# Two transformer layers with latent and flow attention and mixture-of-experts feed-forward

A Trainium2 kernel in raw Bass, and a series of changes to it. Each change is traced through the code, then its result is given.

The kernel loads all weights once, folds some of them together, and then runs a hardware loop of `BATCH` trips, each taking one sequence of 1024 rows through two layers. The tensor engine does projections, transposes and expert matmuls into the eight PSUM banks; the scalar engine copies and activates; the vector engine does norms, routing, element-wise steps and the updates of `x_mid`; gpsimd builds constants and takes a share of the products; the sync engine issues the DMAs. In the second layer the steps of the flow attention are spread over the 32 expert units of the same loop, and each pair of units ends in an `expert_add` into `x_mid`. The loop is ordered by hand with semaphores whose targets grow by a fixed count per trip, including waits of an engine on its own earlier instructions.

## The inputs

The reference program's inputs, by name, type and shape:

~~~text
L0_attn_h_t: float32 [8, 1024, 128]
L0_attn_W_DQ: float32 [128, 32]
L0_attn_b_DQ: float32 [32]
L0_attn_W_UQ: float32 [32, 1024]
L0_attn_b_UQ: float32 [1024]
L0_attn_W_DKV: float32 [128, 32]
L0_attn_b_DKV: float32 [32]
L0_attn_W_UK: float32 [32, 1024]
L0_attn_b_UK: float32 [1024]
L0_attn_W_UV: float32 [32, 1024]
L0_attn_b_UV: float32 [1024]
L0_attn_W_QR: float32 [32, 256]
L0_attn_b_QR: float32 [256]
L0_attn_W_KR: float32 [128, 32]
L0_attn_b_KR: float32 [32]
L0_attn_W_O: float32 [1024, 128]
L0_attn_b_O: float32 [128]
L0_ffn_router_w: float32 [8, 128]
L0_ffn_w_gate: float32 [8, 256, 128]
L0_ffn_w_up: float32 [8, 256, 128]
L0_ffn_w_down: float32 [8, 128, 256]
L1_attn_qkv_w: float32 [384, 128]
L1_attn_qkv_b: float32 [384]
L1_attn_proj_w: float32 [128, 128]
L1_attn_proj_b: float32 [128]
L1_ffn_router_weight: float32 [8, 128]
L1_ffn_router_bias: float32 [8]
L1_ffn_gate_up_proj: float32 [8, 512, 128]
L1_ffn_gate_up_proj_bias: float32 [8, 512]
L1_ffn_down_proj: float32 [8, 128, 256]
L1_ffn_down_proj_bias: float32 [8, 128]
~~~

## The kernel

This version passes the check below. Parts that the changes do not touch are left out, as marked.

~~~python
from contextlib import ExitStack
import numpy as np
import concourse.bass as bass
from concourse import mybir
F32 = mybir.dt.float32
F32R = mybir.dt.float32r
ALU = mybir.AluOpType
ACT = mybir.ActivationFunctionType
X = mybir.AxisListType.X
P = 128
BATCH = 8
SEQ = 1024
NT = SEQ // P
D = 128
BANK = 512
HALVES = SEQ // BANK
LN_EPS = 1e-5
H0, DK, DC, DR = 8, 128, 32, 32
KD = DC + DR
SCALE = 1.0 / float(np.sqrt(DK + DR))
QUAD = P // DC
QUADS = H0 // QUAD
GROUPS = QUADS * NT
TILES = GROUPS * QUAD
STEPS = H0 + TILES
T_LAG = 2
INV_LAG = 1
VALUES_LAG = 3
SCALES_LAG = 7
SCALED_LAG = 8
OUTPUT_LAG = 9
ADDED_LAG = 10
ROUTER_STEP = 8
ROUTER_EXP_STEPS = (18, 20)
GATES_STEP = QUAD + NT * QUAD + 3
UNIT_STEP = STEPS + T_LAG
NORM_STATS = 8
NORM_VAR = 13
NORM_APPLY = 17
NEXT_TRANSPOSE = 14
H1, D1 = 16, 8
EPS1 = 1e-6
E, F = 8, 256
FH = F // P
UNITS = E * FH * HALVES
JITTER2 = 0.02
TOP_K = 4
ALPHA, LIMIT = 1.702, 7.0
MINUS_INF = -3.0e38
EARLY_UNITS = 4
FLOW_SIGMOID = 0
FLOW_SUMS = 4
FLOW_WEIGHTS = (3, 4, 5, 6, 7, 8)
FLOW_SUMS2 = 11
FLOW_CONSERVED = (10, 11, 12, 13)
FLOW_ALLOC = 14
FLOW_VALUES = 15
FLOW_KV = 19
FLOW_OUT = 22
FLOW_HEADS = 25
FLOW_PROJ = 28
PAIRS = UNITS // 2
DOWN_LAG = 2
H_SLOTS = 8
DVE_STEPS = 50
DVE_STEPS_BEFORE = 2
def step_of(t):
    return t + (t // (NT * QUAD) + 1) * QUAD
def use_of(w):
    quad, s = divmod(w, QUAD + NT * QUAD)
    if not 0 <= w < STEPS:
        return None, None
    return (quad * QUAD + s, None) if s < QUAD else (None, quad * NT * QUAD + s - QUAD)
def group_at(w, lag):
    t = use_of(w - lag)[1]
    return t // QUAD if t is not None and t % QUAD == QUAD - 1 else None
def unit(u):
    return 2 * (u // 4) + u % 2, (u // 2) % 2
def split_used(f):
    return 4 * (f // 2) + 2 + f % 2 + 1
class Signal:
    def __init__(self, sem, per, start):
        self.sem, self.per, self.start = sem, per, start
    def at(self, b, k):
        return k if b is None else b.times(self.per) + (self.start + k)
class Sequence:
    def __init__(self, engine, index):
        self.engine, self.index, self.products = engine, index, {}
    def times(self, n):
        if n not in self.products:
            self.products[n] = self.engine.snap(self.index * n)
        return self.products[n]
def two_layer_kernel(nc, ins, out):
    with ExitStack() as ctx:
        def sb(name, shape, dt=F32):
            return ctx.enter_context(nc.sbuf_tensor(name, shape, dt))
        def signal(name, per=0, start=0):
            return Signal(ctx.enter_context(nc.semaphore(name)), per, start)
# ... lines 99 to 127 left out
        def heads(x):
            return x.rearrange("p n (h d) -> p n h d", d=D1)
        def per_head(x):
            return x.rearrange("p (n h) -> p n h", n=NT).unsqueeze(3).to_broadcast([P, NT, H1, D1])
# ... lines 132 to 169 left out
        w_down = [sb(f"w_down{l}", [P, E * FH, D]) for l in range(2)]
        w_router = [sb(f"w_router{l}", [P, E]) for l in range(2)]
        b_router = sb("b_router", [P, E])
        b_gate = sb("b_gate", [P, E * FH])
        b_up = sb("b_up", [P, E * FH])
        b_rows = sb("b_rows", [DC + 1, D])
        w_qkv = sb("w_qkv", [P, 3 * D])
        b_qkv = sb("b_qkv", [P, 3 * D])
        w_proj = sb("w_proj", [P, D])
        take = [0]
        def prep(parts, *shape):
            n = int(np.prod(shape))
            v = room[0:parts, take[0]:take[0] + n]
            take[0] += n
            return v.rearrange("p (a b) -> p a b", a=shape[0]) if len(shape) > 1 else v
        uq_T = prep(P, H0, DC + 1)
        uk_T = prep(P, H0, DC)
# ... lines 187 to 194 left out
        ps = ctx.enter_context(nc.psum_tensor("ps", [P, 8, BANK], F32))
        def banks(a, n=2):
            return ps[:, a:a + n, :].rearrange("p a b -> p (a b)")
        weights_in = signal("weights_in")
        pool_consts = signal("pool_consts")
        prep_mm = signal("prep_mm")
        prep_sb = signal("prep_sb")
# ... lines 202 to 231 left out
        o_added = signal("o_added", GROUPS)
        x_high_ready = signal("x_high_ready", 2)
        x_low_ready = signal("x_low_ready", 2)
        w_high_ready = signal("w_high_ready", 2 * E * FH)
        w_low_ready = signal("w_low_ready", 2 * E * FH)
        logits_mm = signal("logits_mm", 2)
        shift_ready = signal("shift_ready", 3)
        r_exp_done = signal("r_exp_done", 3)
        gate_ready = signal("gate_ready", 2)
        gateT_mm = signal("gateT_mm", 1)
        gateT_ready = signal("gateT_ready", 1)
        gu_ready = signal("gu_ready", 2 * UNITS)
        gate_lim = signal("gate_lim", UNITS)
        tanh_done = signal("tanh_done", 2 * UNITS)
        gate_copied = signal("gate_copied", UNITS)
        up_copied = signal("up_copied", UNITS)
        g_free = signal("g_free", 2 * UNITS)
        h_ready = signal("h_ready", UNITS + UNITS // 2)
        h_odd = signal("h_odd", UNITS // 2)
        down_done = signal("down_done", 2 * PAIRS)
        y_added = signal("y_added", 2 * PAIRS, start=1)
        qkv_mm = signal("qkv_mm", NT)
        z_ready = signal("z_ready", NT)
        sig_tanh = signal("sig_tanh", 1)
        qk_ready = signal("qk_ready", 1)
        sums_mm = signal("sums_mm", 2)
        sums2_taken = signal("sums2_taken", 1)
        inv_flow_ready = signal("inv_flow_ready", 1)
        weighted_q = signal("weighted_q", 1)
        weighted_k = signal("weighted_k", 1)
        qnT_mm = signal("qnT_mm", 2)
        qnT_ready = signal("qnT_ready", 2)
        conserved_ready = signal("conserved_ready", 1)
        flow_act = signal("flow_act", 2)
        v_ready = signal("v_ready", 1)
        kv_mm = signal("kv_mm", 1)
        kv_ready = signal("kv_ready", 1)
        heads_mm = signal("heads_mm", 2)
        heads_ready = signal("heads_ready", 2)
        headsT_mm = signal("headsT_mm", 2)
        headsT_ready = signal("headsT_ready", 2)
        proj_mm = signal("proj_mm", 2)
        proj_added = signal("proj_added", 2)
        loads = [
            (uq_T, "UQ_T"), (uk_T, "UK_T"), (uv_T, "UV_T"), (wo_heads, "W_O"), (b_uv, "b_UV"), (dq_T, "DQ_T"),
            (b_dq1, "b_DQ1"), (q_rope, "Q_rope"), (w_k[:, :], "W_K"), (b_k[:, :], "b_K"), (w_dkv[:, :], "W_DKV"),
            (w_gate_up[0][:, :, :, :], "gate_up0"), (w_down[0][:, :, :], "down0"),
            (w_router[0][:, :], "router0"), (w_qkv[:, :], "W_QKV"), (w_proj[:, :], "W_PROJ"),
            (w_gate_up[1][:, :, :, :], "gate_up1"), (w_down[1][:, :, :], "down1"),
            (w_router[1][:, :], "router1"), (b_gate[:, :], "b_gate"), (b_up[:, :], "b_up"),
        ]
        rows = [(b_dkv, "b_DKV", DC), (b_o_in, "b_O", D), (b_qkv, "b_QKV", 3 * D),
                (b_router, "b_ROUTER", E)]
        ALL_WEIGHTS = 16 * (len(loads) + len(rows) + 2)
        block = ctx.enter_context(nc.Block())
        @block.sync
        def _(sp):
            for dst, name in loads:
                sp.dma_start(dst, ins[name]).then_inc(weights_in.sem, 16)
            for dst, name, n in rows:
                sp.dma_start(dst[:, 0:n], ins[name].partition_broadcast(P)).then_inc(weights_in.sem, 16)
            sp.wait_ge(pool_consts.sem, 2)
            sp.dma_start(b_rows[0:E, :], ins["b_down"]).then_inc(weights_in.sem, 16)
            sp.dma_start(b_rows[DC:DC + 1, :], ins["b_PROJ"].partition_broadcast(1)).then_inc(weights_in.sem, 16)
            sp.dma_start(x_in[:, :, :], ins["x"][0, :, :].rearrange("(n p) d -> p n d", p=P)
                         ).then_inc(x_loaded.sem, 16)
            sp.sem_inc(y_stored.sem, 1)
            with sp.Fori(0, BATCH) as index:
                b = Sequence(sp, index)
                sp.wait_ge(x_taken.sem, x_taken.at(b, 1))
                sp.dma_start(x_in[:, :, :], ins["x"][bass.ds(sp.snap((index + 1) % BATCH), 1), :, :].rearrange("a (n p) d -> p (a n) d", p=P)
                             ).then_inc(x_loaded.sem, 16)
                sp.wait_ge(proj_added.sem, proj_added.at(b, 2))
                sp.wait_ge(y_added.sem, y_added.at(b, 2 * PAIRS))
                sp.dma_start(out[bass.ds(index, 1), :, :].rearrange("a (n p) d -> p (a n) d", p=P), x_mid[:, :, :]
                             ).then_inc(y_stored.sem, 16)
            sp.wait_ge(y_stored.sem, y_stored.per * BATCH + 1)
        @block.gpsimd
        def _(pool):
            nc.gpsimd.memset(minus_half[:, :], -0.5).then_inc(pool_consts.sem, 1)
            nc.gpsimd.memset(b_rows[:, :], 0.0).then_inc(pool_consts.sem, 1)
            nc.gpsimd.memset(gate_wT[:, :], 1.0).then_inc(pool_consts.sem, 1)
            nc.gpsimd.memset(ident[:, :], 0.0).then_inc(pool_consts.sem, 1)
            nc.gpsimd.memset(ones_column[:, :], 1.0).then_inc(pool_consts.sem, 1)
            nc.gpsimd.memset(same_head[:, :, :], 1.0).then_inc(pool_consts.sem, 1)
            nc.gpsimd.memset(earlier[:, :, :], 1.0).then_inc(pool_consts.sem, 1)
            pool.wait_ge(pool_consts.sem, 7)
            nc.gpsimd.affine_select(out=ident[:, :], in_=ident[:, :], compare_op=ALU.not_equal, fill=1.0, base=0,
                                    pattern=[[-1, P]], channel_multiplier=1).then_inc(pool_consts.sem, 1)
            nc.gpsimd.affine_select(out=same_head[:, :, :], in_=same_head[:, :, :], compare_op=ALU.is_ge, fill=0.0,
                                    base=0, pattern=[[-D1, H1], [0, D1]], channel_multiplier=1
                                    ).then_inc(pool_consts.sem, 1)
            pool.wait_ge(pool_consts.sem, 9)
            nc.gpsimd.affine_select(out=same_head[:, :, :], in_=same_head[:, :, :], compare_op=ALU.is_ge, fill=0.0,
                                    base=D1 - 1, pattern=[[D1, H1], [0, D1]], channel_multiplier=-1
                                    ).then_inc(pool_consts.sem, 1)
            nc.gpsimd.affine_select(out=earlier[:, :, :], in_=earlier[:, :, :], compare_op=ALU.is_ge, fill=0.0,
                                    base=-1, pattern=[[1, E], [-1, E]], channel_multiplier=0
                                    ).then_inc(pool_consts.sem, 1)
            def inverse_deviation(b, k):
                pool.wait_ge(var_ready.sem, var_ready.at(b, k))
                nc.gpsimd.tensor_tensor(rstd[:, :], var_eps[:, :], minus_half[:, :], ALU.pow
                                        ).then_inc(rstd_ready.sem, 1)
            inverse_deviation(None, 1)
            with pool.Fori(0, BATCH) as index:
                b = Sequence(pool, index)
                inverse_deviation(b, 1)
                inverse_deviation(b, 2)
                for u in range(UNITS):
                    if u % 2 == 1:
                        pool.wait_ge(g_free.sem, g_free.at(b, UNITS + u + 1))
                        if u >= H_SLOTS:
                            pool.wait_ge(down_done.sem, down_done.at(b, PAIRS + (u - H_SLOTS) // 2 + 1))
                        nc.gpsimd.tensor_tensor(ffn_h[u % H_SLOTS], ffn_g[u % 4], ffn_u[u % 4], ALU.mult
                                                ).then_inc(h_odd.sem, 1)
                    if u == FLOW_WEIGHTS[4]:
                        pool.wait_ge(inv_flow_ready.sem, inv_flow_ready.at(b, 1))
                        nc.gpsimd.tensor_tensor(heads(weighted[:, :, D:2 * D]), heads(flow_k),
                                                per_head(inv_flow[:, 1, :]), ALU.mult).then_inc(weighted_k.sem, 1)
                    if u == FLOW_VALUES:
                        pool.wait_ge(flow_act.sem, flow_act.at(b, 2))
                        nc.gpsimd.tensor_tensor(heads(v_comp), heads(flow_v), per_head(source_exp), ALU.mult
                                                ).then_inc(v_ready.sem, 1)
        @block.scalar
        def _(act):
            act.wait_ge(weights_in.sem, ALL_WEIGHTS)
            for l in range(2):
                nc.scalar.mul(w_down[l][:, :, :], w_down[l][:, :, :], 0.5).then_inc(prep_act.sem, 1)
            def copy_xT(b, l, before, bank):
                for c in range(2):
                    act.wait_ge(normT_ready.sem, normT_ready.at(b, before + c + 1))
                    nc.scalar.copy(xT[l][:, c * BANK:(c + 1) * BANK], ps[:, bank + c, :]).then_inc(xT_ready.sem, 1)
            def router_exp(b, k):
                act.wait_ge(shift_ready.sem, shift_ready.at(b, k + 1))
                src = r_c if k == 1 else r_a
                nc.scalar.activation(r_exp[:, k % 2, :, :], src[:, :, :], ACT.Exp).then_inc(r_exp_done.sem, 1)
            def copy_gatesT(b):
                act.wait_ge(gateT_mm.sem, gateT_mm.at(b, 1))
                nc.scalar.copy(gate_wT[0:E, :], banks(4)[0:E, :]).then_inc(gateT_ready.sem, 1)
            def make_keys_high(b):
                act.wait_ge(k_proj.sem, k_proj.at(b, 1))
                nc.scalar.activation(probs[KD:P, 1, :].bitcast(F32R), banks(6)[KD:P, :], ACT.Identity,
                                     bias=b_k[KD:P, :])
                nc.scalar.activation(keys[0:KD, :], banks(6)[0:KD, :], ACT.Identity, bias=b_k[0:KD, :]
                                     ).then_inc(keys_high.sem, 1)
            copy_xT(None, 0, 0, 6)
            make_keys_high(None)
            with act.Fori(0, BATCH) as index:
                b = Sequence(act, index)
                def query_high(h):
                    act.wait_ge(q_proj.sem, q_proj.at(b, h + 1))
                    nc.scalar.activation(q_parts[:, h % QUAD, 0, :], banks(2 * (h % 2)), ACT.Identity,
                                         bias=b_q[:, h:h + 1]).then_inc(q_high.sem, 1)
                def split_high(l):
                    if l == 0:
                        act.wait_ge(scores_ready.sem, scores_ready.at(b, TILES - 2))
                    else:
                        act.wait_ge(xT_ready.sem, xT_ready.at(b, 2))
                    nc.scalar.copy(x_high, xT[l][:, :]).then_inc(x_high_ready.sem, 1)
                def split_weights_high(l, f):
                    if l == 1 or f >= 4:
                        used = (l * UNITS + split_used(f - 4)) if f >= 4 else split_used(E * FH + f - 4)
                        act.wait_ge(gu_ready.sem, gu_ready.at(b, used))
                    nc.scalar.copy(w_split[:, f % 4, 0, :], w_gate_up[l][:, f, :, :].rearrange("p a b -> p (a b)")
                                   ).then_inc(w_high_ready.sem, 1)
# ... lines 397 to 447 left out
                def copies(u):
# ... lines 449 to 454 left out
                    nc.scalar.activation(ffn_g[u % 4], ps[:, u % 2, :], ACT.Identity,
                                         bias=b_gate[:, f:f + 1]).then_inc(gate_copied.sem, 1)
                    nc.scalar.activation(ffn_u[u % 4], ps[:, 2 + u % 2, :], ACT.Identity,
                                         bias=b_up[:, f:f + 1]).then_inc(up_copied.sem, 1)
                for u in range(EARLY_UNITS):
                    copies(u)
# ... lines 461 to 492 left out
        def _(dve):
            dve.wait_ge(weights_in.sem, ALL_WEIGHTS)
            dve.wait_ge(prep_mm.sem, 1)
            for h in range(H0):
# ... lines 497 to 507 left out
            nc.vector.tensor_tensor(b_o[:, :], ps[:, 5, 0:D], b_o_in, ALU.add).then_inc(prep_sb.sem, 1)
            nc.vector.tensor_scalar(b_up[:, :], b_up[:, :], 1.0, None, ALU.add).then_inc(prep_sb.sem, 1)
            dve.wait_ge(prep_sb.sem, H0 + 5)
            b, count = None, [0]
            def link(ins, aggregates_next=False):
                count[0] += 1
                ins.then_inc(dve_step.sem, 1)
                dve.wait_ge(dve_step.sem, dve_step.at(b, count[0]))
                if aggregates_next:
                    nc.vector.memset(spare[:, 0:1], 0.0)
            def norm_stats(x, tiles):
                for n in tiles:
                    last = nc.vector.bn_stats(stats[:, n, :], x[:, n, :])
                return last
            def norm_variance():
                for n in range(NT):
                    last = nc.vector.bn_aggr(mean_var[:, n, :], stats[:, n, :])
                link(last)
                nc.vector.tensor_scalar(var_eps[:, :], mean_var[:, :, 1], LN_EPS, None, ALU.add
                                        ).then_inc(var_ready.sem, 1)
            def norm_apply(l, x, tiles):
                for n in tiles:
                    nc.vector.tensor_scalar(x_norm[l][:, n, :], x[:, n, :], mean_var[:, n, 0:1], rstd[:, n:n + 1],
                                            ALU.subtract, ALU.mult).then_inc(norm_ready.sem, 1)
            def make_keys():
                dve.wait_ge(keys_high.sem, keys_high.at(b, 1))
                nc.vector.scalar_tensor_tensor(keys[KD:P, :], banks(6)[KD:P, :], b_k[KD:P, :], probs[KD:P, 1, :],
                                               ALU.add, ALU.subtract).then_inc(keys_ready.sem, 1)
            nc.vector.memset(spare[:, 1:2], 0.0).then_inc(y_added.sem, 1)
            dve.wait_ge(x_loaded.sem, 16)
            link(norm_stats(x_in, range(NT)), aggregates_next=True)
# ... lines 539 to 543 left out
            with dve.Fori(0, BATCH) as index:
                b, count[0] = Sequence(dve, index), 0
                def wide(v):
                    return v.unsqueeze(2).to_broadcast([P, NT, E])
# ... lines 548 to 628 left out
                def expert_add(l, p):
                    e, c = divmod(p, 2)
                    dve.wait_ge(gate_ready.sem, gate_ready.at(b, l + 1))
                    dve.wait_ge(down_done.sem, down_done.at(b, l * PAIRS + p + 1))
                    if p >= 2:
                        dve.wait_ge(y_added.sem, y_added.at(b, l * PAIRS + p - 1))
                    for i in range(4):
                        n = 4 * c + i
                        last = nc.vector.scalar_tensor_tensor(
                            x_mid[:, n, :], ps[:, 4 + p % 2, i * D:(i + 1) * D], gate_w[:, n, e:e + 1],
                            x_mid[:, n, :], ALU.mult, ALU.add)
                    last.then_inc(y_added.sem, 1)
                route = route_two()
                def split_low(l):
                    dve.wait_ge(x_high_ready.sem, x_high_ready.at(b, l + 1))
                    nc.vector.tensor_tensor(x_low, xT[l][:, :], x_high.bitcast(F32), ALU.subtract
                                            ).then_inc(x_low_ready.sem, 1)
                def split_weights_low(l, f):
                    dve.wait_ge(w_high_ready.sem, w_high_ready.at(b, l * E * FH + f + 1))
                    nc.vector.tensor_tensor(w_split[:, f % 4, 1, :],
                                            w_gate_up[l][:, f, :, :].rearrange("p a b -> p (a b)"),
                                            w_split[:, f % 4, 0, :].bitcast(F32), ALU.subtract
                                            ).then_inc(w_low_ready.sem, 1)
# ... lines 652 to 748 left out
                split_weights_low(1, 1)
                expert_add(0, PAIRS - 1)
                for c in range(2):
                    dve.wait_ge(y_added.sem, y_added.at(b, PAIRS - 1 + c))
                    last = norm_stats(x_mid, range(4 * c, 4 * c + 4))
                link(last, aggregates_next=True)
# ... lines 755 to 767 left out
                def flow_products(x, total):
                    link(nc.vector.scalar_tensor_tensor(tmp, x, EPS1, total.unsqueeze(1).to_broadcast([P, NT, D]),
                                                        ALU.add, ALU.mult))
                def flow_sums(dst):
                    link(nc.vector.tensor_reduce(dst, tmp.rearrange("p n (h d) -> p (n h) d", d=D1), X, ALU.add))
                def flow_step(u):
# ... lines 774 to 783 left out
                    if u == FLOW_WEIGHTS[2]:
                        flow_products(flow_k, sums_eps[:, 0:D])
                    if u == FLOW_WEIGHTS[3]:
                        flow_sums(inv_flow[:, 1, :])
                    if u == FLOW_WEIGHTS[4]:
                        nc.vector.reciprocal(inv_flow[:, :, :], inv_flow[:, :, :]).then_inc(inv_flow_ready.sem, 1)
                        dve.wait_ge(inv_flow_ready.sem, inv_flow_ready.at(b, 1))
                    if u == FLOW_WEIGHTS[5]:
                        nc.vector.tensor_tensor(heads(weighted[:, :, 0:D]), heads(flow_q), per_head(inv_flow[:, 0, :]),
                                                ALU.mult).then_inc(weighted_q.sem, 1)
                    if u == FLOW_CONSERVED[0]:
                        dve.wait_ge(sums_mm.sem, sums_mm.at(b, 2))
                        nc.vector.tensor_scalar(sums_eps, ps[:, 7, 0:2 * D], EPS1, None, ALU.add
                                                ).then_inc(sums2_taken.sem, 1)
                        dve.wait_ge(sums2_taken.sem, sums2_taken.at(b, 1))
                        flow_products(flow_q, sums_eps[:, D:2 * D])
                    if u == FLOW_CONSERVED[1]:
                        flow_sums(conserved[:, 0, :])
                    if u == FLOW_CONSERVED[2]:
                        flow_products(flow_k, sums_eps[:, 0:D])
                    if u == FLOW_CONSERVED[3]:
                        flow_sums(conserved[:, 1, :])
                        link(nc.vector.tensor_scalar(conserved[:, :, :], conserved[:, :, :], EPS1, None, ALU.add))
                        nc.vector.tensor_scalar(conserved[:, 1, :], conserved[:, 1, :], 1.0, -1.0, ALU.min, ALU.max
                                                ).then_inc(conserved_ready.sem, 1)
                    if u == FLOW_VALUES:
                        dve.wait_ge(flow_act.sem, flow_act.at(b, 1))
                        link(nc.vector.tensor_scalar(sink_alloc, sink_alloc, 0.5, 0.5, ALU.mult, ALU.add))
                    if u == FLOW_KV - 1:
                        dve.wait_ge(kv_mm.sem, kv_mm.at(b, 1))
                        link(nc.vector.tensor_reduce(
                            source_inv[:, :], ps[:, 7, 0:NT * H1].rearrange("p (n h) -> p h n", n=NT), X, ALU.add))
                        nc.vector.reciprocal(source_inv[:, :], source_inv[:, :])
                        link(nc.vector.scalar_tensor_tensor(kv, ps[:, 6, 0:D], float(SEQ),
                                                            same_head[:, :, :].rearrange("p h d -> p (h d)"),
                                                            ALU.mult, ALU.mult))
                        nc.vector.tensor_tensor(kv.rearrange("p (h d) -> p h d", d=D1),
                                                kv.rearrange("p (h d) -> p h d", d=D1),
                                                source_inv[:, :].unsqueeze(2).to_broadcast([P, H1, D1]), ALU.mult
                                                ).then_inc(kv_ready.sem, 1)
                    if u == FLOW_OUT - 1:
                        for c in range(2):
                            dve.wait_ge(heads_mm.sem, heads_mm.at(b, c + 1))
                            half = slice(4 * c, 4 * c + 4)
                            nc.vector.tensor_tensor(heads(heads_out[:, half, :]),
                                                    ps[:, 6 + c, :].rearrange("p (n h d) -> p n h d", n=4, d=D1),
                                                    per_head(sink_alloc)[:, half, :, :], ALU.mult
                                                    ).then_inc(heads_ready.sem, 1)
                    if u == FLOW_PROJ - 1:
                        dve.wait_ge(y_added.sem, y_added.at(b, PAIRS + (u - 3) // 2 + 1))
                        for c in range(2):
                            dve.wait_ge(proj_mm.sem, proj_mm.at(b, c + 1))
                            nc.vector.tensor_tensor(
                                x_mid[:, 4 * c:4 * c + 4, :], x_mid[:, 4 * c:4 * c + 4, :],
                                ps[:, 6 + c, :].rearrange("p (n d) -> p n d", d=D), ALU.add
                            ).then_inc(proj_added.sem, 1)
                for u in range(UNITS):
                    if u % 2 == 1 and u // 2 + 3 < E * FH:
                        split_weights_low(1, u // 2 + 3)
                    dve.wait_ge(gate_copied.sem, gate_copied.at(b, u + 1))
                    nc.vector.tensor_scalar(ffn_g[u % 4], ffn_g[u % 4], LIMIT, None, ALU.min
                                            ).then_inc(gate_lim.sem, 1)
                    dve.wait_ge(up_copied.sem, up_copied.at(b, u + 1))
                    nc.vector.tensor_scalar(ffn_u[u % 4], ffn_u[u % 4], 1.0 + LIMIT, 1.0 - LIMIT,
                                            ALU.min, ALU.max)
                    dve.wait_ge(tanh_done.sem, tanh_done.at(b, UNITS + u + 1))
                    nc.vector.scalar_tensor_tensor(ffn_g[u % 4], ffn_t[:, u % 2, :], 1.0, ffn_g[u % 4],
                                                   ALU.add, ALU.mult).then_inc(g_free.sem, 1)
                    if u % 2 == 0:
                        dve.wait_ge(g_free.sem, g_free.at(b, UNITS + u + 1))
                        if u >= H_SLOTS:
                            dve.wait_ge(down_done.sem, down_done.at(b, PAIRS + (u - H_SLOTS) // 2 + 1))
                        nc.vector.tensor_tensor(ffn_h[u % H_SLOTS], ffn_g[u % 4], ffn_u[u % 4], ALU.mult
                                                ).then_inc(h_ready.sem, 1)
                    if u % 2 == 1 and u >= 3:
                        if u == FLOW_PROJ + 1:
                            dve.wait_ge(proj_added.sem, proj_added.at(b, 2))
                        expert_add(1, (u - 3) // 2)
                    flow_step(u)
                expert_add(1, PAIRS - 1)
                make_keys()
                assert count[0] == DVE_STEPS, count[0]
        @block.tensor
        def _(pe):
            pe.wait_ge(weights_in.sem, ALL_WEIGHTS)
            pe.wait_ge(pool_consts.sem, 11)
            for h in range(H0):
                mm = nc.tensor.matmul(ps[0:DC + 1, 0, h * DC:(h + 1) * DC], uq_T[:, h, :], uk_T[:, h, :],
                                      start=True, stop=True)
            mm.then_inc(prep_mm.sem, 1)
            for h in range(H0):
                nc.tensor.matmul(ps[DC * (h % QUAD):DC * (h % QUAD + 1), 4, (h // QUAD) * D:(h // QUAD + 1) * D],
                                 uv_T[:, h, :], wo_heads[:, h, :], start=True, stop=True)
            for h in range(H0):
                nc.tensor.matmul(ps[:, 5, 0:D], b_uv[:, h:h + 1].to_broadcast([P, P]), wo_heads[:, h, :],
                                 start=(h == 0), stop=(h == H0 - 1))
            pe.wait_ge(prep_sb.sem, H0)
            for h in range(H0):
                nc.tensor.matmul(ps[:, 1, h:h + 1], absorbed[:, h, :], b_dq1, start=True, stop=True)
            for c in range(2):
                last = nc.tensor.matmul(ps[:, 2 + c, :], dq_T,
                                        absorbed[0:DC, 4 * c:4 * c + 4, :].rearrange("p a b -> p (a b)"),
                                        start=True, stop=True)
            last.then_inc(prep_mm.sem, 1)
            pe.wait_ge(prep_sb.sem, H0 + 5)
            pe.wait_ge(prep_act.sem, 2)
            def transpose_norm(b, l, bank):
                for n in range(NT):
                    pe.wait_ge(norm_ready.sem, norm_ready.at(b, l * NT + n + 1))
                    mm = nc.tensor.transpose(ps[:, bank + n // 4, (n % 4) * P:(n % 4 + 1) * P], x_norm[l][:, n, :],
                                             ident[:, :])
                    if n % 4 == 3:
                        mm.then_inc(normT_ready.sem, 1)
            def key_projection(b, before):
                pe.wait_ge(xT_ready.sem, xT_ready.at(b, before + 2))
                for c in range(HALVES):
                    mm = nc.tensor.matmul(ps[:, 6 + c, :], w_k[:, :], xT[0][:, c * BANK:(c + 1) * BANK],
                                          start=True, stop=True)
                mm.then_inc(k_proj.sem, 1)
            def router(b, l, bank, column):
                for n in range(NT):
                    mm = nc.tensor.matmul(ps[:, bank, column + n * E:column + (n + 1) * E],
                                          xT[l][:, n * P:(n + 1) * P], w_router[l][:, :], start=True, stop=True)
                mm.then_inc(logits_mm.sem, 1)
            def gates_transpose(b):
                pe.wait_ge(gate_ready.sem, gate_ready.at(b, 2))
                for n in range(NT):
                    mm = nc.tensor.transpose(ps[0:E, 4 + n // 4, (n % 4) * P:(n % 4 + 1) * P], gate_w[:, n, :],
                                             ident[:, :])
                mm.then_inc(gateT_mm.sem, 1)
            def experts(b, l, beside):
                def gate_up(u):
                    f, c = unit(u)
                    if u >= 2:
                        if l == 0:
# ... lines 919 to 932 left out
                def down(p):
# ... lines 934 to 939 left out
                    if p >= 2:
                        pe.wait_ge(y_added.sem, y_added.at(b, l * PAIRS + p - 1))
                    for i in range(4):
                        for k in range(FH):
# ... lines 944 to 969 left out
            with pe.Fori(0, BATCH) as index:
# ... lines 971 to 1013 left out
                def output(g):
                    pe.wait_ge(u_scaled.sem, u_scaled.at(b, g + 1))
                    nc.tensor.matmul(ps[:, 6 + g % 2, 2 * P:3 * P], o_latent[:, g % 2, :], w_o[:, g // NT, :],
                                     start=True, stop=True).then_inc(o_ready.sem, 1)
                def queries(h):
                    for c in range(HALVES):
                        mm = nc.tensor.matmul(ps[:, 2 * (h % 2) + c, :], w_q[:, h, :],
                                              xT[0][:, c * BANK:(c + 1) * BANK], start=True, stop=True)
                    mm.then_inc(q_proj.sem, 1)
                def attention_step(w):
                    before_h, before_t = use_of(w - 2)
                    if w == 0:
                        pe.wait_ge(y_added.sem, y_added.at(b, 0))
                    elif w == 1:
                        pass
# ... lines 1029 to 1060 left out
                def flow_step(u):
                    if u == FLOW_SUMS:
                        pe.wait_ge(qk_ready.sem, qk_ready.at(b, 1))
                        for n in range(NT):
                            mm = nc.tensor.matmul(ps[:, 6, 0:2 * D], ones, qkv[:, n, 0:2 * D], start=(n == 0),
                                                  stop=(n == NT - 1))
                        mm.then_inc(sums_mm.sem, 1)
                    if u == FLOW_SUMS2:
                        pe.wait_ge(weighted_q.sem, weighted_q.at(b, 1))
                        pe.wait_ge(weighted_k.sem, weighted_k.at(b, 1))
                        for n in range(NT):
                            mm = nc.tensor.matmul(ps[:, 7, 0:2 * D], ones, weighted[:, n, :], start=(n == 0),
                                                  stop=(n == NT - 1))
                        mm.then_inc(sums_mm.sem, 1)
                    if u in (FLOW_SUMS2, FLOW_SUMS2 + 1):
                        c = u - FLOW_SUMS2
                        if c == 1:
                            pe.wait_ge(qnT_ready.sem, qnT_ready.at(b, 1))
                        for i in range(4):
                            mm = nc.tensor.transpose(ps[:, 6, i * P:(i + 1) * P], weighted[:, 4 * c + i, 0:D],
                                                     ident[:, :])
                        mm.then_inc(qnT_mm.sem, 1)
                    if u == FLOW_KV:
                        pe.wait_ge(xT_ready.sem, xT_ready.at(b, 4))
                        pe.wait_ge(v_ready.sem, v_ready.at(b, 1))
                        for n in range(NT):
                            nc.tensor.matmul(ps[:, 6, 0:D], qkv[:, n, D:2 * D], v_comp[:, n, :], start=(n == 0),
                                             stop=(n == NT - 1))
                        nc.tensor.matmul(ps[:, 7, 0:NT * H1], ones, source_exp, start=True, stop=True
                                         ).then_inc(kv_mm.sem, 1)
                    if u == FLOW_OUT:
                        pe.wait_ge(kv_ready.sem, kv_ready.at(b, 1))
                        pe.wait_ge(qnT_ready.sem, qnT_ready.at(b, 2))
                        for n in range(NT):
                            mm = nc.tensor.matmul(ps[:, 6 + n // 4, (n % 4) * D:(n % 4 + 1) * D],
                                                  q_normT[:, n * P:(n + 1) * P], kv, start=True, stop=True)
                            if n % 4 == 3:
                                mm.then_inc(heads_mm.sem, 1)
                    if u == FLOW_HEADS:
                        for n in range(NT):
                            if n % 4 == 0:
                                pe.wait_ge(heads_ready.sem, heads_ready.at(b, n // 4 + 1))
                            mm = nc.tensor.transpose(ps[:, 6 + n // 4, (n % 4) * P:(n % 4 + 1) * P],
                                                     heads_out[:, n, :], ident[:, :])
                            if n % 4 == 3:
                                mm.then_inc(headsT_mm.sem, 1)
                    if u == FLOW_PROJ:
                        pe.wait_ge(headsT_ready.sem, headsT_ready.at(b, 2))
                        for n in range(NT):
                            nc.tensor.matmul(ps[:, 6 + n // 4, (n % 4) * D:(n % 4 + 1) * D],
                                             heads_outT[:, n * P:(n + 1) * P], w_proj[:, :], start=True, stop=False)
                            mm = nc.tensor.matmul(ps[:, 6 + n // 4, (n % 4) * D:(n % 4 + 1) * D],
                                                  gate_wT[:, n * P:(n + 1) * P], b_rows[:, :], start=False, stop=True)
                            if n % 4 == 3:
                                mm.then_inc(proj_mm.sem, 1)
                    if u == NEXT_TRANSPOSE:
                        pe.wait_ge(qnT_ready.sem, qnT_ready.at(b, 2))
                        pe.wait_ge(sums2_taken.sem, sums2_taken.at(b, 1))
                        transpose_norm(b, 0, 6)
                experts(b, 1, flow_step)
                pe.wait_ge(proj_added.sem, proj_added.at(b, 2))
                key_projection(b, 2)
def kernel(**inputs):
    import concourse.bacc as _bacc
    from concourse.bass_utils import run_bass_kernel_spmd as _run
    def get(name):
        return np.asarray(inputs[name])
    def head_T(w, heads):
        return w.reshape(w.shape[0], heads, -1).transpose(2, 1, 0)
    def stack(w, bias):
        return np.concatenate([w, bias[None, :]], axis=0)
    a0, a1, f0, f1 = "L0_attn_", "L1_attn_", "L0_ffn_", "L1_ffn_"
    key_w = np.concatenate([get(a0 + "W_DKV"), get(a0 + "W_KR")], axis=1)
    key_b = np.concatenate([get(a0 + "b_DKV"), get(a0 + "b_KR")])
    gu = get(f1 + "gate_up_proj")
    gu_b = get(f1 + "gate_up_proj_bias")
    def gate_up(gate, up):
        return np.stack([w.transpose(2, 0, 1).reshape(D, E * FH, P) for w in (gate, up)], axis=2)
    def down(w):
        return w.transpose(2, 0, 1).reshape(FH, P, E, D).transpose(1, 2, 0, 3).reshape(P, E * FH, D)
    def column(bias):
        return bias.reshape(E * FH, P).T
    arrays = {
        "x": get(a0 + "h_t"),
        "UQ_T": head_T(stack(get(a0 + "W_UQ"), get(a0 + "b_UQ")), H0),
        "UK_T": head_T(get(a0 + "W_UK"), H0),
        "UV_T": head_T(get(a0 + "W_UV"), H0),
        "W_O": get(a0 + "W_O").reshape(H0, DK, D).transpose(1, 0, 2),
        "b_UV": get(a0 + "b_UV").reshape(H0, DK).T,
        "DQ_T": get(a0 + "W_DQ").T,
        "b_DQ1": np.concatenate([get(a0 + "b_DQ"), np.ones(1, np.float32)])[:, None],
        "Q_rope": stack(get(a0 + "W_QR"), get(a0 + "b_QR")).reshape(DC + 1, H0, DR),
        "W_K": np.concatenate([key_w, key_w], axis=1),
        "b_K": np.concatenate([key_b, key_b])[:, None],
        "W_DKV": get(a0 + "W_DKV"),
        "gate_up0": gate_up(get(f0 + "w_gate"), get(f0 + "w_up")),
        "down0": down(get(f0 + "w_down")),
        "router0": get(f0 + "router_w").T,
        "W_QKV": get(a1 + "qkv_w").T,
        "W_PROJ": get(a1 + "proj_w").T,
        "gate_up1": gate_up(gu[:, 0:F, :], gu[:, F:2 * F, :]),
        "down1": down(get(f1 + "down_proj")),
        "router1": get(f1 + "router_weight").T,
        "b_gate": column(gu_b[:, 0:F]),
        "b_up": column(gu_b[:, F:2 * F]),
        "b_down": get(f1 + "down_proj_bias"),
        "b_DKV": get(a0 + "b_DKV"),
        "b_O": get(a0 + "b_O"),
        "b_QKV": get(a1 + "qkv_b"),
        "b_PROJ": get(a1 + "proj_b"),
        "b_ROUTER": get(f1 + "router_bias"),
    }
    nc = _bacc.Bacc("TRN2", target_bir_lowering=False, num_devices=1)
    arrays = {f"in_{k}": np.ascontiguousarray(v) for k, v in arrays.items()}
    ins = {k[3:]: nc.dram_tensor(k, v.shape, mybir.dt.from_np(v.dtype), kind="ExternalInput").ap()
           for k, v in arrays.items()}
    out = nc.dram_tensor("out", (BATCH, SEQ, D), F32, kind="ExternalOutput").ap()
    nc.disable_value_cache = True
    two_layer_kernel(nc, ins, out)
    r = _run(nc, [arrays], core_ids=[0])
    return r.results[0]["out"]
~~~

## The check

Each version is built for the chip and then run in the instruction-level simulator with its race detector on. The run must end, and the outputs must be finite and agree with the reference within bounds. A version can fail by a data race (a PSUM bank conflict among them), a semaphore race, a deadlock, NaN or inf, wrong values, a read of memory that it has not written, or a refusal by the build. The simulator fills memory that was never written with NaN and refuses most reads of bytes that still belong to an earlier tile.

## Change 1, to the kernel above

~~~diff
--- before.py
+++ after.py
@@ -278,11 +278,11 @@
             (w_gate_up[0][:, :, :, :], "gate_up0"), (w_down[0][:, :, :], "down0"),
             (w_router[0][:, :], "router0"), (w_qkv[:, :], "W_QKV"), (w_proj[:, :], "W_PROJ"),
             (w_gate_up[1][:, :, :, :], "gate_up1"), (w_down[1][:, :, :], "down1"),
-            (w_router[1][:, :], "router1"), (b_gate[:, :], "b_gate"), (b_up[:, :], "b_up"),
+            (w_router[1][:, :], "router1"), (b_gate[:, :], "b_gate"), (b_up[:, :], "b_up"), (b_rows[:, :], "b_rows"),
         ]
         rows = [(b_dkv, "b_DKV", DC), (b_o_in, "b_O", D), (b_qkv, "b_QKV", 3 * D),
                 (b_router, "b_ROUTER", E)]
-        ALL_WEIGHTS = 16 * (len(loads) + len(rows) + 2)
+        ALL_WEIGHTS = 16 * (len(loads) + len(rows))
         block = ctx.enter_context(nc.Block())
         @block.sync
         def _(sp):
@@ -290,9 +290,6 @@
                 sp.dma_start(dst, ins[name]).then_inc(weights_in.sem, 16)
             for dst, name, n in rows:
                 sp.dma_start(dst[:, 0:n], ins[name].partition_broadcast(P)).then_inc(weights_in.sem, 16)
-            sp.wait_ge(pool_consts.sem, 2)
-            sp.dma_start(b_rows[0:E, :], ins["b_down"]).then_inc(weights_in.sem, 16)
-            sp.dma_start(b_rows[DC:DC + 1, :], ins["b_PROJ"].partition_broadcast(1)).then_inc(weights_in.sem, 16)
             sp.dma_start(x_in[:, :, :], ins["x"][0, :, :].rearrange("(n p) d -> p n d", p=P)
                          ).then_inc(x_loaded.sem, 16)
             sp.sem_inc(y_stored.sem, 1)
@@ -309,19 +306,18 @@
         @block.gpsimd
         def _(pool):
             nc.gpsimd.memset(minus_half[:, :], -0.5).then_inc(pool_consts.sem, 1)
-            nc.gpsimd.memset(b_rows[:, :], 0.0).then_inc(pool_consts.sem, 1)
             nc.gpsimd.memset(gate_wT[:, :], 1.0).then_inc(pool_consts.sem, 1)
             nc.gpsimd.memset(ident[:, :], 0.0).then_inc(pool_consts.sem, 1)
             nc.gpsimd.memset(ones_column[:, :], 1.0).then_inc(pool_consts.sem, 1)
             nc.gpsimd.memset(same_head[:, :, :], 1.0).then_inc(pool_consts.sem, 1)
             nc.gpsimd.memset(earlier[:, :, :], 1.0).then_inc(pool_consts.sem, 1)
-            pool.wait_ge(pool_consts.sem, 7)
+            pool.wait_ge(pool_consts.sem, 6)
             nc.gpsimd.affine_select(out=ident[:, :], in_=ident[:, :], compare_op=ALU.not_equal, fill=1.0, base=0,
                                     pattern=[[-1, P]], channel_multiplier=1).then_inc(pool_consts.sem, 1)
             nc.gpsimd.affine_select(out=same_head[:, :, :], in_=same_head[:, :, :], compare_op=ALU.is_ge, fill=0.0,
                                     base=0, pattern=[[-D1, H1], [0, D1]], channel_multiplier=1
                                     ).then_inc(pool_consts.sem, 1)
-            pool.wait_ge(pool_consts.sem, 9)
+            pool.wait_ge(pool_consts.sem, 8)
             nc.gpsimd.affine_select(out=same_head[:, :, :], in_=same_head[:, :, :], compare_op=ALU.is_ge, fill=0.0,
                                     base=D1 - 1, pattern=[[D1, H1], [0, D1]], channel_multiplier=-1
                                     ).then_inc(pool_consts.sem, 1)
@@ -830,7 +826,6 @@
                                                     per_head(sink_alloc)[:, half, :, :], ALU.mult
                                                     ).then_inc(heads_ready.sem, 1)
                     if u == FLOW_PROJ - 1:
-                        dve.wait_ge(y_added.sem, y_added.at(b, PAIRS + (u - 3) // 2 + 1))
                         for c in range(2):
                             dve.wait_ge(proj_mm.sem, proj_mm.at(b, c + 1))
                             nc.vector.tensor_tensor(
@@ -856,8 +851,6 @@
                         nc.vector.tensor_tensor(ffn_h[u % H_SLOTS], ffn_g[u % 4], ffn_u[u % 4], ALU.mult
                                                 ).then_inc(h_ready.sem, 1)
                     if u % 2 == 1 and u >= 3:
-                        if u == FLOW_PROJ + 1:
-                            dve.wait_ge(proj_added.sem, proj_added.at(b, 2))
                         expert_add(1, (u - 3) // 2)
                     flow_step(u)
                 expert_add(1, PAIRS - 1)
@@ -866,7 +859,7 @@
         @block.tensor
         def _(pe):
             pe.wait_ge(weights_in.sem, ALL_WEIGHTS)
-            pe.wait_ge(pool_consts.sem, 11)
+            pe.wait_ge(pool_consts.sem, 10)
             for h in range(H0):
                 mm = nc.tensor.matmul(ps[0:DC + 1, 0, h * DC:(h + 1) * DC], uq_T[:, h, :], uk_T[:, h, :],
                                       start=True, stop=True)
@@ -1163,11 +1156,11 @@
         "router1": get(f1 + "router_weight").T,
         "b_gate": column(gu_b[:, 0:F]),
         "b_up": column(gu_b[:, F:2 * F]),
-        "b_down": get(f1 + "down_proj_bias"),
+        "b_rows": np.concatenate([get(f1 + "down_proj_bias"), np.zeros((DC - E, D), np.float32),
+                                  get(a1 + "proj_b")[None, :]], axis=0),
         "b_DKV": get(a0 + "b_DKV"),
         "b_O": get(a0 + "b_O"),
         "b_QKV": get(a1 + "qkv_b"),
-        "b_PROJ": get(a1 + "proj_b"),
         "b_ROUTER": get(f1 + "router_bias"),
     }
     nc = _bacc.Bacc("TRN2", target_bir_lowering=False, num_devices=1)
~~~

The change fills `b_rows` by one DMA of a host-built array, drops its memset and two row loads with counts lowered to match, and removes the `y_added` and `proj_added` waits around the projection add. Two things are to be checked: whether the lowered `pool_consts` and `ALL_WEIGHTS` thresholds still cover every producer, and whether each `x_mid` update by `expert_add` and the projection completes before the next reads it.

Without the `b_rows` memset, six memsets and four `affine_select` instructions increment `pool_consts`. The waits ask for 6 after the memsets, 8 after the first two selects and 10 on the tensor engine. `loads` has 22 entries and `rows` has 4, so 26 DMAs give 416 increments, which is `ALL_WEIGHTS`. These thresholds cover every producer.

`FLOW_PROJ - 1` is 27. At u = 27 the vector engine runs `expert_add(1, 12)`; p = 12 gives c = 0, so four instructions write `x_mid` tiles 0 to 3. `flow_step(27)` then reads `x_mid[:, 0:4, :]`. The wait left there, on `proj_mm`, counts matmuls that read `heads_outT`, `w_proj`, `gate_wT` and `b_rows`. The wait inside `expert_add` asks for `PAIRS + 11`, which covers pairs 0 to 10.

So nothing orders the projection add after pair 12's writes to the same tiles, and queue order on the vector engine is no fence for data. The other removal, before u = 29's `expert_add`, still leaves u = 28's `g_free` wait in between.

Verdict: it fails with a data race.

Result: the version failed with a data race.

~~~text
RaceCondition: Single-core race (core 0)
READ(x_mid) without proper synchronization with prior op WRITE(x_mid) which is DVE instruction #682, but this READ is only synchronized with DVE instructions through #679.
Prior Instruction I-7627 : DVE TensorScalarPtr wait:S[y_added]>=R[DVE_tmp_7624] out=[dt.float32@x_mid_set:[[1024, 128], [1, 128]]] in=[dt.float32@ps_set+2048:[[4096, 128], [1, 128]], dt.float32@gate_w_set+6:[[64, 128], [1, 1]], dt.float32@x_mid_set:[[1024, 128], [1, 128]]] op0=AluOpType.mult reverse0=False op1=AluOpType.add reverse1=False apply_transpose=False is_tensor_scalar_addr=False is_scalar_tensor_tensor=True is_tensor_tensor_scan=False negate_second_output=False 
[cut]
~~~

## Change 2, to the kernel above

~~~diff
--- before.py
+++ after.py
@@ -856,8 +856,6 @@
                         nc.vector.tensor_tensor(ffn_h[u % H_SLOTS], ffn_g[u % 4], ffn_u[u % 4], ALU.mult
                                                 ).then_inc(h_ready.sem, 1)
                     if u % 2 == 1 and u >= 3:
-                        if u == FLOW_PROJ + 1:
-                            dve.wait_ge(proj_added.sem, proj_added.at(b, 2))
                         expert_add(1, (u - 3) // 2)
                     flow_step(u)
                 expert_add(1, PAIRS - 1)
~~~

The change removes the vector engine's wait on `proj_added` ahead of `expert_add` at `u == FLOW_PROJ + 1`. Two things are to be checked: whether the projection's adds into `x_mid` are complete, by some other wait, before that `expert_add` reads the same tiles, and whether the remaining `proj_added` waits on the sync and tensor engines still order the output store and the key projection.

`FLOW_PROJ` is 28, so the projection adds run in `flow_step(27)`: c = 0 on `x_mid` tiles 0 to 3, c = 1 on tiles 4 to 7. At u = 29 `expert_add(1, 13)` has c = 1 and reads tiles 4 to 7. Between them stands u = 28. Its `scalar_tensor_tensor`, queued behind both adds, increments `g_free`, and because 28 is even, `dve.wait_ge(g_free.sem, g_free.at(b, UNITS + u + 1))` waits for that very increment. The queue is a strict FIFO, so that increment comes after both adds. The Trainium skill, page "VectorE: DVE Perf Modes", states that a semaphore removes the stale read after a same-engine write. The adds are complete before they are read.

`proj_added` rises twice per trip, once for each c, and its target `proj_added.at(b, 2)` is 2b + 2. The sync engine waits for it, and for `y_added.at(b, 2 * PAIRS)`, before the output store. The tensor engine waits for it before `key_projection(b, 2)`. Both targets still need both adds of the trip.

Verdict: it passes the check.

Result: the version passed the check.

## Change 3, to the kernel above

~~~diff
--- before.py
+++ after.py
@@ -278,11 +278,11 @@
             (w_gate_up[0][:, :, :, :], "gate_up0"), (w_down[0][:, :, :], "down0"),
             (w_router[0][:, :], "router0"), (w_qkv[:, :], "W_QKV"), (w_proj[:, :], "W_PROJ"),
             (w_gate_up[1][:, :, :, :], "gate_up1"), (w_down[1][:, :, :], "down1"),
-            (w_router[1][:, :], "router1"), (b_gate[:, :], "b_gate"), (b_up[:, :], "b_up"),
+            (w_router[1][:, :], "router1"), (b_gate[:, :], "b_gate"), (b_up[:, :], "b_up"), (b_rows[:, :], "b_rows"),
         ]
         rows = [(b_dkv, "b_DKV", DC), (b_o_in, "b_O", D), (b_qkv, "b_QKV", 3 * D),
                 (b_router, "b_ROUTER", E)]
-        ALL_WEIGHTS = 16 * (len(loads) + len(rows) + 2)
+        ALL_WEIGHTS = 16 * (len(loads) + len(rows))
         block = ctx.enter_context(nc.Block())
         @block.sync
         def _(sp):
@@ -290,9 +290,6 @@
                 sp.dma_start(dst, ins[name]).then_inc(weights_in.sem, 16)
             for dst, name, n in rows:
                 sp.dma_start(dst[:, 0:n], ins[name].partition_broadcast(P)).then_inc(weights_in.sem, 16)
-            sp.wait_ge(pool_consts.sem, 2)
-            sp.dma_start(b_rows[0:E, :], ins["b_down"]).then_inc(weights_in.sem, 16)
-            sp.dma_start(b_rows[DC:DC + 1, :], ins["b_PROJ"].partition_broadcast(1)).then_inc(weights_in.sem, 16)
             sp.dma_start(x_in[:, :, :], ins["x"][0, :, :].rearrange("(n p) d -> p n d", p=P)
                          ).then_inc(x_loaded.sem, 16)
             sp.sem_inc(y_stored.sem, 1)
@@ -309,19 +306,18 @@
         @block.gpsimd
         def _(pool):
             nc.gpsimd.memset(minus_half[:, :], -0.5).then_inc(pool_consts.sem, 1)
-            nc.gpsimd.memset(b_rows[:, :], 0.0).then_inc(pool_consts.sem, 1)
             nc.gpsimd.memset(gate_wT[:, :], 1.0).then_inc(pool_consts.sem, 1)
             nc.gpsimd.memset(ident[:, :], 0.0).then_inc(pool_consts.sem, 1)
             nc.gpsimd.memset(ones_column[:, :], 1.0).then_inc(pool_consts.sem, 1)
             nc.gpsimd.memset(same_head[:, :, :], 1.0).then_inc(pool_consts.sem, 1)
             nc.gpsimd.memset(earlier[:, :, :], 1.0).then_inc(pool_consts.sem, 1)
-            pool.wait_ge(pool_consts.sem, 7)
+            pool.wait_ge(pool_consts.sem, 6)
             nc.gpsimd.affine_select(out=ident[:, :], in_=ident[:, :], compare_op=ALU.not_equal, fill=1.0, base=0,
                                     pattern=[[-1, P]], channel_multiplier=1).then_inc(pool_consts.sem, 1)
             nc.gpsimd.affine_select(out=same_head[:, :, :], in_=same_head[:, :, :], compare_op=ALU.is_ge, fill=0.0,
                                     base=0, pattern=[[-D1, H1], [0, D1]], channel_multiplier=1
                                     ).then_inc(pool_consts.sem, 1)
-            pool.wait_ge(pool_consts.sem, 9)
+            pool.wait_ge(pool_consts.sem, 8)
             nc.gpsimd.affine_select(out=same_head[:, :, :], in_=same_head[:, :, :], compare_op=ALU.is_ge, fill=0.0,
                                     base=D1 - 1, pattern=[[D1, H1], [0, D1]], channel_multiplier=-1
                                     ).then_inc(pool_consts.sem, 1)
@@ -866,7 +862,7 @@
         @block.tensor
         def _(pe):
             pe.wait_ge(weights_in.sem, ALL_WEIGHTS)
-            pe.wait_ge(pool_consts.sem, 11)
+            pe.wait_ge(pool_consts.sem, 10)
             for h in range(H0):
                 mm = nc.tensor.matmul(ps[0:DC + 1, 0, h * DC:(h + 1) * DC], uq_T[:, h, :], uk_T[:, h, :],
                                       start=True, stop=True)
@@ -1163,7 +1159,8 @@
         "router1": get(f1 + "router_weight").T,
         "b_gate": column(gu_b[:, 0:F]),
         "b_up": column(gu_b[:, F:2 * F]),
-        "b_down": get(f1 + "down_proj_bias"),
+        "b_rows": np.concatenate([get(f1 + "down_proj_bias"), np.zeros((DC - E, D), np.float32),
+                                  get(a1 + "proj_b")[None, :]], axis=0),
         "b_DKV": get(a0 + "b_DKV"),
         "b_O": get(a0 + "b_O"),
         "b_QKV": get(a1 + "qkv_b"),
~~~

The change builds `b_rows` on the host and loads it with one DMA, dropping its memset, the two row loads and one count from each `pool_consts` wait. Two things are to be checked: whether the concatenated array has the shape and row order that the matmul with `gate_wT` expects, and whether the `pool_consts` thresholds 6, 8 and 10 and the new `ALL_WEIGHTS` match the remaining increments.

`b_rows` is `[DC + 1, D]`, that is 33 rows of 128. The host array stacks 8 rows of `down_proj_bias`, `DC - E` = 24 zero rows and one row of `proj_b`: 33 rows, with the projection bias in row 32 = `DC`. Those are the places that the memset and the two row loads used to fill. In the matmul, `gate_wT` has gates in rows `0:E` from `copy_gatesT` and 1.0 from its memset below them. Rows 8 to 31 therefore multiply zeros, and row 32 adds the bias once.

Six memsets remain, so 6 before the first select means all of them. The selects on `ident` and `same_head` bring 8, the value awaited before `same_head` is read again. The last two selects bring 10, the tensor engine's target.

`loads` has 22 entries and `rows` has 4. Their 26 DMAs post 416 on `weights_in`, and `ALL_WEIGHTS` is 16 * 26 = 416. Every wait asks for exactly what its producers supply, and the `b_rows` load is among them.

Verdict: it passes the check.

Result: the version passed the check.

## Change 4, on top of change 3

~~~diff
--- before.py
+++ after.py
@@ -852,8 +852,6 @@
                         nc.vector.tensor_tensor(ffn_h[u % H_SLOTS], ffn_g[u % 4], ffn_u[u % 4], ALU.mult
                                                 ).then_inc(h_ready.sem, 1)
                     if u % 2 == 1 and u >= 3:
-                        if u == FLOW_PROJ + 1:
-                            dve.wait_ge(proj_added.sem, proj_added.at(b, 2))
                         expert_add(1, (u - 3) // 2)
                     flow_step(u)
                 expert_add(1, PAIRS - 1)
@@ -1164,7 +1162,6 @@
         "b_DKV": get(a0 + "b_DKV"),
         "b_O": get(a0 + "b_O"),
         "b_QKV": get(a1 + "qkv_b"),
-        "b_PROJ": get(a1 + "proj_b"),
         "b_ROUTER": get(f1 + "router_bias"),
     }
     nc = _bacc.Bacc("TRN2", target_bir_lowering=False, num_devices=1)
~~~

The change removes the vector engine's `proj_added` wait before `expert_add` at `u == FLOW_PROJ + 1`, and deletes the `b_PROJ` entry from the host arrays. Two things are to be checked: whether no remaining code looks up `ins["b_PROJ"]`, and whether another wait makes the projection's writes to `x_mid` complete before `expert_add` reads those tiles.

In the version it starts from, the sync engine's DMAs take their inputs from `loads`, from `rows` and from `ins["x"]`. The 22 names in `loads` end with `"b_rows"`, and `rows` names `"b_DKV"`, `"b_O"`, `"b_QKV"` and `"b_ROUTER"`. The projection bias enters through `get(a1 + "proj_b")[None, :]` inside the `"b_rows"` array, which reads the caller's inputs and not the deleted entry. Each lookup finds its key.

The projection adds are issued in `flow_step(27)` on `x_mid` tiles 0 to 3 and 4 to 7. `expert_add(1, 13)` at u = 29 reads tiles 4 to 7. In between, u = 28 issues a `scalar_tensor_tensor` with `.then_inc(g_free.sem, 1)`, and the even branch waits for `g_free.at(b, UNITS + u + 1)`, the count that this instruction brings. It stands behind both adds in a strict FIFO, so the wait is met only after both have completed. A semaphore wait makes such a read safe, and here one stands between writer and reader.

Verdict: it passes the check.

Result: the version passed the check.

## Change 5, to the kernel above

This one passes the check and is taken as given; a later change starts from it.

~~~diff
--- before.py
+++ after.py
@@ -866,7 +866,7 @@
         @block.tensor
         def _(pe):
             pe.wait_ge(weights_in.sem, ALL_WEIGHTS)
-            pe.wait_ge(pool_consts.sem, 11)
+            pe.wait_ge(pool_consts.sem, 10)
             for h in range(H0):
                 mm = nc.tensor.matmul(ps[0:DC + 1, 0, h * DC:(h + 1) * DC], uq_T[:, h, :], uk_T[:, h, :],
                                       start=True, stop=True)
~~~

## Change 6, on top of change 5

~~~diff
--- before.py
+++ after.py
@@ -282,7 +282,7 @@
         ]
         rows = [(b_dkv, "b_DKV", DC), (b_o_in, "b_O", D), (b_qkv, "b_QKV", 3 * D),
                 (b_router, "b_ROUTER", E)]
-        ALL_WEIGHTS = 16 * (len(loads) + len(rows) + 2)
+        ALL_WEIGHTS = 16 * (len(loads) + len(rows))
         block = ctx.enter_context(nc.Block())
         @block.sync
         def _(sp):
@@ -321,7 +321,7 @@
             nc.gpsimd.affine_select(out=same_head[:, :, :], in_=same_head[:, :, :], compare_op=ALU.is_ge, fill=0.0,
                                     base=0, pattern=[[-D1, H1], [0, D1]], channel_multiplier=1
                                     ).then_inc(pool_consts.sem, 1)
-            pool.wait_ge(pool_consts.sem, 9)
+            pool.wait_ge(pool_consts.sem, 8)
             nc.gpsimd.affine_select(out=same_head[:, :, :], in_=same_head[:, :, :], compare_op=ALU.is_ge, fill=0.0,
                                     base=D1 - 1, pattern=[[D1, H1], [0, D1]], channel_multiplier=-1
                                     ).then_inc(pool_consts.sem, 1)
~~~

The change lowers `ALL_WEIGHTS` by two DMAs' worth of increments, with both `b_rows` loads still issued, and lowers gpsimd's second `pool_consts` wait from 9 to 8. Two things are to be checked: whether the second `affine_select` on `same_head` starts only after the first has completed, and whether reaching `ALL_WEIGHTS` on `weights_in` guarantees that every tensor read after it has landed.

The seven memsets bring `pool_consts` to 7. The select on `ident` brings the eighth increment and the first select on `same_head` the ninth. The second select on `same_head` reads `in_=same_head[:, :, :]`, which the ninth incrementer writes, and the wait before it now asks for 8. Eight is reached when the select on `ident` completes. The first `same_head` select can still be in progress: a Pool instruction completes only when its writes have landed for all eight cores, while a core takes up the next instruction once its own share is done. No wait therefore orders the read of `same_head` after the write.

`weights_in` carries a second fault. The sync engine issues 21 + 4 + 2 = 27 DMAs, worth 432, and `ALL_WEIGHTS` is 400, so it can be reached with two loads outstanding. That fault is met later. The selects follow a few small memsets, whereas 400 cannot be reached without the megabyte loads of `gate_up` and `down`: the other 23 DMAs give only 368.

Verdict: it fails with a data race.

Result: the version failed with a data race.

~~~text
RaceCondition: Single-core race (core 0)
READ(same_head) without proper synchronization with prior op WRITE(same_head) which is Pool instruction #14, but this READ is only synchronized with Pool instructions through #13.
Prior Instruction I-130 :  PL TensorScalarAffineSelect out=[dt.float32@same_head_set:[[128, 128], [1, 128]]] in=[R[Pool_zero], dt.float32@same_head_set:[[128, 128], [1, 128]]] base=0 pattern=[[-8, 16], [0, 8]] channel_multiplier=1 compare_op=AluOpType.is_ge fill_value=nan  update:S[pool_consts]++1
Current Instruction I-132 :  PL TensorScalarAffineSelect wait:S[pool_consts]>=8 out=[dt.float32@same_head_set:[[128, 128], [1, 128]]] in=[R[Pool_zero], dt.float32@same_head_set:[[128, 128], [1, 128]]] base=7 pattern=[[8, 16], [0, 8]] channel_multiplier=-1 compare_op=AluOpType.is_ge fill_value=nan  update:S[pool_consts]++1
~~~

## Change 7, to the kernel above

~~~diff
--- before.py
+++ after.py
@@ -315,7 +315,7 @@
             nc.gpsimd.memset(ones_column[:, :], 1.0).then_inc(pool_consts.sem, 1)
             nc.gpsimd.memset(same_head[:, :, :], 1.0).then_inc(pool_consts.sem, 1)
             nc.gpsimd.memset(earlier[:, :, :], 1.0).then_inc(pool_consts.sem, 1)
-            pool.wait_ge(pool_consts.sem, 7)
+            pool.wait_ge(pool_consts.sem, 6)
             nc.gpsimd.affine_select(out=ident[:, :], in_=ident[:, :], compare_op=ALU.not_equal, fill=1.0, base=0,
                                     pattern=[[-1, P]], channel_multiplier=1).then_inc(pool_consts.sem, 1)
             nc.gpsimd.affine_select(out=same_head[:, :, :], in_=same_head[:, :, :], compare_op=ALU.is_ge, fill=0.0,
~~~

The change lowers gpsimd's first wait on `pool_consts` from 7 to 6, with all seven memsets still ahead of it. Two things are to be checked: whether six increments guarantee that the memsets of `ident` and `same_head` are complete before the first two `affine_select` instructions, and whether the memset of `earlier` is ordered before the `affine_select` that reads it.

The memsets are queued as `minus_half`, `b_rows`, `gate_wT`, `ident`, `ones_column`, `same_head`, `earlier`, each with one increment. The Trainium skill, page "GPSIMD Engine Reference", states that a core starts an instruction after its share of the one before, and that an instruction completes when all eight cores have finished. The seventh memset thus cannot complete ahead of the sixth, and the count of 6 stands for the first six. `ident` is the fourth and `same_head` the sixth, so the first two selects read finished tiles.

The memset of `earlier` is the seventh and may still run at that point, but the two selects released by the wait touch only `ident` and `same_head`. The select on `earlier` stands behind `pool.wait_ge(pool_consts.sem, 9)`. Ahead of that wait there are seven memsets and two selects, nine increments in all, so 9 requires every one of them, the memset of `earlier` included. The tensor engine's wait for 11 still counts all eleven instructions.

Verdict: it passes the check.

Result: the version passed the check.

## Change 8, to the kernel above

~~~diff
--- before.py
+++ after.py
@@ -282,7 +282,7 @@
         ]
         rows = [(b_dkv, "b_DKV", DC), (b_o_in, "b_O", D), (b_qkv, "b_QKV", 3 * D),
                 (b_router, "b_ROUTER", E)]
-        ALL_WEIGHTS = 16 * (len(loads) + len(rows) + 2)
+        ALL_WEIGHTS = 16 * (len(loads) + len(rows))
         block = ctx.enter_context(nc.Block())
         @block.sync
         def _(sp):
~~~

The change lowers `ALL_WEIGHTS` by two DMAs' worth of increments, while the sync engine still issues both `b_rows` loads on `weights_in`. Two things are to be checked: whether the scalar, vector and tensor engines' waits for `ALL_WEIGHTS` guarantee that every weight they then read has landed, and whether both `b_rows` loads are ordered before the projection matmul that reads `b_rows`.

The sync engine issues 21 DMAs from `loads`, 4 from `rows` and 2 into `b_rows`, each with `.then_inc(weights_in.sem, 16)`, so 432 increments arrive. `ALL_WEIGHTS` is now 16 * 25 = 400. The scalar engine waits for it and then scales `w_down[l]` in place. The Trainium skill, page "DMA: Bandwidth & Descriptors", states that a DMA's engines finish independently and that completion is not FIFO per issuing engine.

Issuing the `b_rows` loads last therefore settles nothing. They may supply 32 of the 400 while two others, such as `down0` and `down1`, are outstanding. Different sets of increments can satisfy the wait, so it names no definite set of landed weights. The vector and tensor engines wait for the same count.

The `b_rows` loads are counted only on `weights_in`, and the other 25 DMAs alone reach 400, so this wait does not order the projection matmul after them either. That matmul comes deep in the first trip, while the scalar engine's wait heads its queue, so the ambiguous wait is met first.

Verdict: it fails with a semaphore race.

Result: the version failed with a semaphore race.

~~~text
SemaphoreRace: Activation (I-324) waits for semaphore $100 weights_in >= 400, which can be met by SP (I-52) (incremented it to 16), SP (I-53) (incremented it to 32), SP (I-54) (incremented it to 48), SP (I-55) (incremented it to 64), SP (I-56) (incremented it to 80), SP (I-57) (incremented it to 96), SP (I-58) (incremented it to 112), SP (I-59) (incremented it to 128), SP (I-60) (incremented it to 144), SP (I-61) (incremented it to 160), SP (I-62) (incremented it to 176), SP (I-63) (incremented it to 192), SP (I-64) (incremented it to 208), SP (I-65) (incremented it to 224), SP (I-66) (incremented it to 240), SP (I-67) (incremented it to 256), SP (I-68) (incremented it to 272), SP (I-69) (incremented it to 288), SP (I-70) (incremented it to 304), SP (I-71) (incremented it to 320), SP (I-72) (incremented it to 336), SP (I-73) (incremented it to 352), SP (I-74) (incremented it to 368), SP (I-75) (incremented it to 384), SP (I-76) (incremented it to 400) and also by SP (I-54) (incremented it to 48), SP (I-55) (incremented it to 64), SP (I-56) (incremented it to 80), SP (I-57) (incremented it to 96), SP (I-58) (incremented it to 112), SP (I-59) (incremented it to 128), SP (I-60) (incremented it to 144), SP (I-61) (incremented it to 160), SP (I-62) (incremented it to 176), SP (I-63) ( [cut]
~~~
